# A change to a kernel

A Trainium2 kernel in raw Bass. Each change is traced through the code before it is run; then its result is given, and at the end why.

## The inputs

From the reference program:

~~~python
kernel_name = 'mk_decoder_postln_d1_seqx_r4_3c8a14'
~~~

The reference program's inputs, by name, type and shape:

~~~text
x: float32 [16, 128, 256]
ctx_1024: float32 [16, 128, 256]
L0_attn_wq: float32 [16, 256, 16]
L0_attn_bq: float32 [16, 1, 16]
L0_attn_wk: float32 [16, 256, 16]
L0_attn_bk: float32 [16, 1, 16]
L0_attn_wv: float32 [16, 256, 16]
L0_attn_bv: float32 [16, 1, 16]
L0_attn_wo: float32 [256, 256]
L0_attn_bo: float32 [256]
L0_xattn_w: float32 [256]
L0_xattn_u: float32 [256]
L0_ffn_Wg: float32 [8, 256]
L0_ffn_W1: float32 [8, 256, 1024]
L0_ffn_b1: float32 [8, 1024]
L0_ffn_W2: float32 [8, 1024, 256]
L0_ffn_b2: float32 [8, 256]
~~~

## The kernel

This version passes the check below. Parts that the changes do not touch are left out, as marked.

~~~python
import itertools
from contextlib import ExitStack
import concourse.bass as bass
from concourse import mybir
F32 = mybir.dt.float32
F32R = mybir.dt.float32r
F16 = mybir.dt.float16
BF16 = mybir.dt.bfloat16
ALU = mybir.AluOpType
ACT = mybir.ActivationFunctionType
AX_X = mybir.AxisListType.X
P = 128
EPS = 1e-5
def decoder_layer(nc, x, ctx_in, wq, wk, wv, wo, cols, bv, bo, wg, w1, b1, w2, b2, out):
    B, S, D = x.shape
    E, _, F = w1.shape
    H = 16
    DH = D // H
    C = D // P
    HC = H // C
    HQ = HC // 2
    FC = F // P
    G = FC // 2
    PAIR = 2
    NPAIR = B // PAIR
    TOK = PAIR * S
    BOTH = 2 * TOK
    VW = DH + 1
    TWO = 2 * DH
    QUADS = PAIR * C * 2
    UNITS = PAIR * C
    PW = C * F // G
    assert S == P and C == 2 and DH == 16 and BOTH == 512 and NPAIR * PAIR == B
    assert len(JOIN) == NPAIR
    VISITS = JOIN[-1] + E
    KEPT = range(E, JOIN[-2] + E)
    def active(n):
        return [p for p in range(NPAIR) if JOIN[p] <= n < JOIN[p] + E]
    def ring(n):
        return sorted(active(n), key=lambda p: p % 3)
    def units(n):
        return FC if len(active(n)) == 2 else G
    def plan():
        ups = [(n, u) for n in range(VISITS) for u in range(units(n))]
        lines, downs = [[] for _ in range(VISITS)], 0
        for g, (n, u) in enumerate(ups):
            lines[n].append(("U", n, u))
            while downs + LAG + (ups[downs][1] == 0) <= g:
                lines[n].append(("D",) + ups[downs])
                downs += 1
        return lines[:-1] + [lines[-1] + [("D",) + unit for unit in ups[downs:]]]
    ITEMS = plan()
    LINE = [item for line in ITEMS for item in line]
    LAST_DOWN = [max(i for i, (kind, m, _) in enumerate(LINE) if kind == "D" and m == n) for n in range(VISITS)]
    def table(n):
        if n == 0:
            return FREE_FIRST
        return FREE[len(active(n - 1)) - 1][len(active(n)) - 1]
    def splits(n, k):
        return [(n + d, i, q) for d, i, q in table(n).get(k, []) if n + d < VISITS and n + d not in KEPT]
    def loads(n, k):
        return [(n + d, i, q) for d, i, q in table(n).get(k, []) if n + d in KEPT]
    def up_before(i):
        return [LINE[i - 1][1:]] if i > 0 and LINE[i - 1][0] == "U" else []
    def ended(i):
        return [(n, [p for p in range(NPAIR) if n == JOIN[p] + E - 1]) for n in range(VISITS - 1) if LAST_DOWN[n] == i]
    FIRST_UNIT = list(itertools.accumulate((units(n) for n in range(VISITS)), initial=0))
    FIRST_ITEM = list(itertools.accumulate((len(line) for line in ITEMS), initial=0))
    PIECES = FIRST_PIECES + [piece for n in range(VISITS) for k in range(len(ITEMS[n])) for piece in splits(n, k)]
    EVACUATED = list(itertools.accumulate((PAIR * len(active(n)) for n in range(VISITS)), initial=0))
    def down_banks(n):
        return [n % 2] if len(active(n)) == 1 else [0, 1]
    def freed(n, a):
        users = [m for m in range(n) if down_banks(n)[a] in down_banks(m)]
        return EVACUATED[users[-1]] + PAIR * (down_banks(users[-1]).index(down_banks(n)[a]) + 1) if users else 0
    def last_reader(n, q):
        return FIRST_UNIT[n] + (q + 1) * (units(n) // G) - 1
    def places(p):
        if p == 0:
            return {}
        if p <= len(EARLY):
            return EARLY[p - 1]
        return {s: FIRST_ITEM[JOIN[p]] + at for s, at in STEADY.items()}
    AT = [places(p) for p in range(NPAIR)]
    def steps(item):
        return [(p, s) for p in range(NPAIR) for s, at in AT[p].items() if at == item]
    with ExitStack() as ctx:
        def sb(name, shape, dt=F32):
            return ctx.enter_context(nc.sbuf_tensor(name, shape, dt))
        def sem(name):
            return ctx.enter_context(nc.semaphore(name))
# ... lines 92 to 125 left out
        v_hi, v_mid, v_lo = (v_cat[:, :, :, i * VW:(i + 1) * VW] for i in range(3))
        pv_sum = sb("pv_sum", [P, 2, HC, VW])
        neg_max = sb("neg_max", [P, QUADS, HQ])
        probs = sb("probs", [P, 2, 2, HQ, S])
        pt_hi = sb("pt_hi", [P, 2, 2, HQ, S], F16)
        pt_lo = sb("pt_lo", [P, 2, 2, HQ, S], F16)
        inv_sum = sb("inv_sum", [P, UNITS, HC])
        att = sb("att", [P, PAIR, D])
        att_hi = sb("att_hi", [P, C, PAIR * S], F32R)
        att_lo = sb("att_lo", [P, C, PAIR * S], F32R)
        y1 = sb("y1", [P, PAIR, D])
        spare = sb("spare", [P, 1])
        stats = sb("stats", [P, PAIR, 6])
# ... lines 139 to 174 left out
        up_two = ctx.enter_context(nc.psum_tensor("up_ps", [P, 2, BOTH], F32))
        down_two = ctx.enter_context(nc.psum_tensor("down_ps", [P, 2, 512], F32))
        bank_two = [ctx.enter_context(nc.psum_tensor(f"bank{i}", [P, 2, 512], F32)) for i in range(2)]
# ... lines 178 to 180 left out
        def piece(w, i, q):
            if i == 0:
                return w[:].rearrange("p (c f) -> p c f", c=C)[:, :, q * F // G:(q + 1) * F // G]
            return w[:].rearrange("p (c d) -> p c d", c=FC)[:, q * FC // G:(q + 1) * FC // G, :]
        w_parts = nc.dram_tensor("w_parts", [E, 2, 2, G, P, PW], F32, kind="Internal").ap()
        def by_piece(t, i):
            return t.rearrange("p (c f) -> p c f", c=C if i == 0 else FC // G)
        def raw(m, i):
            return w_raw[:, m % RAW].rearrange("p (c f) -> p c f", c=C if i == 0 else FC // G)
        def turn_of(n):
            return n if n < E else n - len(KEPT)
        def sequence(n, i, q):
            return PIECES.index((n, i, q))
        def by_chunk(t):
            return t.rearrange("p (c n) -> p c n", c=C)
        def by_head(t):
            return t.rearrange("p (h t) -> p h t", h=HQ)
        def by_tile(t):
            return t.rearrange("p (j d) -> p j d", j=PAIR)
        def by_cjt(t):
            return t.rearrange("p (c j t) -> p c j t", c=C, j=PAIR)
# ... lines 202 to 228 left out
        max_ready = sem("max_ready")
        shifted = sem("shifted")
        probs_ready = sem("probs_ready")
        pt_ps = sem("pt_ps")
        pt_hi_ready = sem("pt_hi_ready")
        pt_ready = sem("pt_ready")
        pv_ps = sem("pv_ps")
        pv_summed = sem("pv_summed")
        inv_ready = sem("inv_ready")
        att_ready = sem("att_ready")
        att_t_ps = sem("att_t_ps")
        att_hi_ready = sem("att_hi_ready")
        att_t_ready = sem("att_t_ready")
# ... lines 242 to 292 left out
        CONSTS = 7
        def first(p):
            return p == 0
        def direct(p):
            return p < DIRECT
        def second(p):
            return p == 1
        def head_banks(p):
            if second(p):
                return down_ps[0], down_ps[1], down_ps[0], up_ps[0]
            if first(p):
                return bank[0], bank[2], bank[1], up_ps[0]
            return bank[3], bank[2], bank[1], bank[3]
        def k_chunk(p, c):
            return (bank[2], down_ps[0])[c][:, 0:TOK] if first(p) else by_chunk(head_banks(p)[1])[:, c, :]
        def q_chunk(p, c):
            return (bank[1], down_ps[1])[c][:, 0:TOK] if first(p) else by_chunk(head_banks(p)[2])[:, c, :]
        def chunk_done(p, c):
            return C * p + (c + 1 if first(p) else C)
        def back_bank(b, c):
            return by_chunk(bank[0])[:, c, :] if second(b) else bank[c][:, 0:TOK]
        def logits_bank(b):
            return bank[0] if first(b) else bank[2]
        def gate_banks(b):
            return (down_ps[1], down_ps[1]) if first(b) else (bank[1], bank[3]) if second(b) else (bank[0], bank[0])
        def score_banks(p, u):
            if first(p) and u == 1:
                return up_two, down_two
            if second(p) and u < 2:
                return bank_two[1], down_two
            return bank_two
        def by_tile_head(t, half=0):
            return t[:, :, half * 2 * S:(half + 1) * 2 * S].rearrange("p b (a t) -> p b a t", a=2)
        def half(p, u):
            return u // 3 if first(p) else u % 2
        def turned(p, u):
            return (down_ps, up_ps, up_ps, bank[2:4])[u] if first(p) else bank[2:4] if u % 2 == 0 else bank[0:2]
        def value_bank(p, u):
            return (down_ps[0], down_ps[1], bank[0], bank[1])[u] if first(p) else bank[2 - 2 * (u % 2)]
        def values_by_head(t):
            return t[:].rearrange("p j (h e) -> p j h e", h=H)
        block = ctx.enter_context(nc.Block())
        @block.sync
        def _(sp):
            def load_x(p):
                sp.wait_ge(xt_ps, p)
                sp.wait_ge(x_bo_ready, p)
                sp.dma_start(x_in[:], x[PAIR * p:PAIR * (p + 1)].rearrange("j s d -> s j d")).then_inc(x_loaded, 16)
            def load_ctx(p):
                sp.wait_ge(ctx_t_ps, p)
                sp.dma_start(ctx_sb[:], ctx_in[PAIR * p:PAIR * (p + 1)].rearrange("j s d -> s j d")).then_inc(ctx_loaded, 16)
            def load_piece(m):
                if m >= len(PIECES):
                    return
                n, i, q = PIECES[m]
                if m >= RAW:
                    before, which, part = PIECES[m - RAW]
                    sp.wait_ge((w1_ready, w2_ready)[which], G * turn_of(before) + part + 1)
                if i == 0:
                    src = w1[n % E].rearrange("(c p) f -> p c f", p=P)[:, :, q * F // G:(q + 1) * F // G]
                else:
                    src = w2[n % E].rearrange("(c p) d -> p c d", p=P)[:, q * FC // G:(q + 1) * FC // G, :]
                sp.dma_start(raw(m, i), src).then_inc(raw_loaded[m % RAW], 16)
            def keep(n, i, q):
                sp.wait_ge((w1_ready, w2_ready)[i], G * n + q + 1)
                for part, t in enumerate(((w1_hi, w1_lo), (w2_hi, w2_lo))[i]):
                    sp.dma_start(by_piece(w_parts[n, i, part, q], i), piece(t, i, q).bitcast(F32)).then_inc(kept[i][q], 16)
            def load_kept(n, i, q):
                sp.wait_ge(kept[i][q], 16 * 2 * E)
                sp.wait_ge((up_done, down_done)[i], last_reader(n - 1, q) + 1)
                for part, t in enumerate(((w1_hi, w1_lo), (w2_hi, w2_lo))[i]):
                    sp.dma_start(piece(t, i, q).bitcast(F32), by_piece(w_parts[n % E, i, part, q], i)).then_inc(kept_loaded[i][q], 16)
            def store(p):
                sp.wait_ge(out_ready, p + 1)
                sp.dma_start(out[PAIR * p:PAIR * (p + 1)].rearrange("j s d -> s j d"), acc[:, p % 2]).then_inc(stored, 16)
            sp.dma_start(x_in[:], x[0:PAIR].rearrange("j s d -> s j d")).then_inc(x_loaded, 16)
            for i in PROJECTIONS:
                sp.dma_start(projections[:, i], (wq, wk, wv, wo)[i].rearrange("(c p) d -> p c d", p=P)).then_inc(proj_loaded[i], 16)
            sp.dma_start(bqk[:], cols[:, 0:2, :]).then_inc(cols_loaded, 16)
            sp.dma_start(wu[:], cols[:, 2:4, :]).then_inc(cols_loaded, 16)
            sp.dma_start(bv_all[:], bv.rearrange("(a d) -> a d", a=1).to_broadcast([P, D])).then_inc(bv_loaded, 16)
            for m in range(3):
                load_piece(m)
            sp.dma_start(bo_all[:], bo.rearrange("(a d) -> a d", a=1).to_broadcast([P, D])).then_inc(consts_loaded, 16)
            for c in range(C):
                sp.dma_start(wg_raw[:, c, :], wg[c]).then_inc(consts_loaded, 16)
            sp.dma_start(b1_all[:], b1).then_inc(consts_loaded, 16)
            for i in range(3):
                sp.dma_start(b2_raw[i * E:(i + 1) * E], b2).then_inc(consts_loaded, 16)
            sp.dma_start(ctx_sb[:], ctx_in[0:PAIR].rearrange("j s d -> s j d")).then_inc(ctx_loaded, 16)
            for m in range(3, RAW - 4):
                load_piece(m)
            sp.wait_ge(proj_ready, 4)
            for m in range(RAW - 4, RAW):
                load_piece(m)
            load_x(1)
            for m in range(len(FIRST_PIECES)):
                load_piece(m + RAW)
            for first_piece in FIRST_PIECES:
                keep(*first_piece)
            load_ctx(1)
            for n in range(VISITS):
                for k in range(len(ITEMS[n])):
                    for visit, i, q in splits(n, k):
                        load_piece(sequence(visit, i, q) + RAW)
                    for visit, i, q in splits(n, k):
                        if visit < E:
                            keep(visit, i, q)
                    for visit, i, q in loads(n, k):
                        load_kept(visit, i, q)
# ... lines 403 to 412 left out
            store(NPAIR - 1)
            sp.wait_ge(stored, 16 * NPAIR)
        @block.tensor
        def _(pe):
            def product(ps, hi, lo, rhs_hi, rhs_lo, first=True, last=True):
                nc.tensor.matmul(ps, hi, rhs_hi, start=first, stop=False)
                nc.tensor.matmul(ps, hi, rhs_lo, start=False, stop=False)
                return nc.tensor.matmul(ps, lo, rhs_hi, start=False, stop=last)
            def project(ps, which, c):
                for kc in range(C):
                    cols = slice(c * P, (c + 1) * P)
                    mm = product(ps, proj_hi[:, which, kc, cols], proj_lo[:, which, kc, cols],
                                 xt_hi[:, kc, :], xt_lo[:, kc, :], kc == 0, kc == C - 1)
                return mm
            def project_rows(ps, which, j, rows_hi, rows_lo):
                for kc in range(C):
                    rows = slice(j * S, (j + 1) * S)
                    mm = product(ps, rows_hi[:, kc, rows], rows_lo[:, kc, rows],
                                 proj_hi[:, which, kc, :], proj_lo[:, which, kc, :], kc == 0, kc == C - 1)
                return mm
            def turn(dst, src):
                for c in range(C):
                    for j in range(PAIR):
                        mm = nc.tensor.transpose(dst[:, c, j * S:(j + 1) * S], src[:, j, c * P:(c + 1) * P], ident[:])
                return mm
            def scores(p, u):
                c, j = divmod(u, PAIR)
                rows = slice(j * S, (j + 1) * S)
                if j == 0:
                    pe.wait_ge(kd_ready, C * p + c + 1)
                    pe.wait_ge(q_ready, chunk_done(p, c))
                if u == 2 and not first(p):
                    pe.wait_ge(att_ready, UNITS * p + 2)
                    if second(p - 1):
                        pe.wait_ge(x2_biased, p)
                if first(p) and u == 1:
                    pe.wait_ge(k_rest_ready, C)
                    pe.wait_ge(q_ready, C)
                    pe.wait_ge(v_step, 1)
                if first(p) and u == 2:
                    pe.wait_ge(probs_ready, 2)
                for last, (q, k) in enumerate(((q_hi, 0), (q_hi, 1), (q_lo, 0))):
                    for r in range(HC // 2):
                        at = slice(r * TWO, (r + 1) * TWO)
                        mm = nc.tensor.matmul(by_tile_head(score_banks(p, u)[r // 2], half(p, u))[:, r % 2], q[at, c, rows],
                                              kd[at, k, c, :, rows], start=last == 0, stop=last == 2)
                        if last == 2 and r % 2:
                            mm.then_inc(scores_ps, 1)
            def turn_probs(p, u):
                if first(p) and u == 0:
                    pe.wait_ge(probs_ready, 4)
                if first(p) and u == 2:
                    pe.wait_ge(pt_ready, 4)
                if first(p) and u == 3:
                    pe.wait_ge(probs_ready, QUADS)
                if not first(p) and u % 2 == 0:
                    if direct(p):
                        pe.wait_ge(probs_ready, QUADS * p + 2 * u + 4)
                    else:
                        pe.wait_ge(shifted, QUADS * (p - DIRECT) + 2 * u + 4)
                if second(p) and u == 1:
                    pe.wait_ge(route_step, 1)
                for i in range(2):
                    g = 2 * u + i
                    pe.wait_ge(probs_ready, QUADS * p + (g + 1))
                    for h in range(HQ):
                        mm = nc.tensor.transpose(by_head(turned(p, u)[i])[:, h, :], probs[:, u % 2, i, h, :], ident[:])
                    mm.then_inc(pt_ps, 1)
            def weigh_values(p, u):
                c, j = divmod(u, PAIR)
                if u == 0:
                    pe.wait_ge(v_step, 5 * (p + 1))
                if first(p) and u >= 2:
                    pe.wait_ge(probs_ready, QUADS)
                for i in range(2):
                    pe.wait_ge(pt_ready, QUADS * p + (2 * u + i + 1))
                    for h in range(HQ):
                        slot = i * HQ + h
                        ps = value_bank(p, u)[:, slot * 3 * VW:(slot + 1) * 3 * VW]
                        head = c * HC + i * HQ + h
                        hi, lo = pt_hi[:, u % 2, i, h, :], pt_lo[:, u % 2, i, h, :]
                        nc.tensor.matmul(ps, hi, v_cat[:, j, head, :], start=True, stop=False, skip_group_check=True)
                        mm = nc.tensor.matmul(ps[:, 0:2 * VW], lo, v_cat[:, j, head, 0:2 * VW], start=False, stop=True,
                                              skip_group_check=True)
                    mm.then_inc(pv_ps, 1)
            def attend(p, s):
                x_ps, k_bank, q_bank, v_bank = head_banks(p)
                if s == X:
                    pe.wait_ge(x_loaded, 16 * (p + 1))
                    if second(p):
                        pe.wait_ge(att_ready, 1)
                    if p > 1:
                        pe.wait_ge(y1_sum, p)
# ... lines 506 to 526 left out
                        pe.wait_ge(route_step, 5 * (p - 1) + 1)
                    if p > 2:
                        pe.wait_ge(x2_biased, p)
                for u in range(UNITS):
                    if s == SCORES[u]:
                        scores(p, u)
                    if s == TURN[u]:
                        turn_probs(p, u)
                    if s == VALUES[u]:
                        weigh_values(p, u)
                if s == ATT:
                    pe.wait_ge(att_ready, UNITS * (p + 1))
                    turn(by_chunk(bank[2]), att).then_inc(att_t_ps, 1)
                if s == WO:
# ... lines 541 to 557 left out
            def route(b, part):
# ... lines 559 to 574 left out
                            nc.tensor.matmul(ps, x2t_hi[:, kc, b % 3, rows], wg_both[:, kc].rearrange("p k e -> p (k e)"),
                                             start=kc == 0, stop=False, skip_group_check=True)
                            mm = nc.tensor.matmul(ps[:, 0:E], x2t_lo[:, kc, b % 3, rows], wg_both[:, kc, 0, :],
                                                  start=False, stop=kc == C - 1, skip_group_check=True)
                    mm.then_inc(logits_ps, 1)
                if part == 4:
                    pe.wait_ge(gate_all_ready, b + 1)
                    for t in range(PAIR):
                        mm = nc.tensor.transpose(gate_banks(b)[0][0:3 * E, t * S:(t + 1) * S],
                                                 gate_all[:, t].rearrange("p k e -> p (k e)").bitcast(F32), ident[:])
                    mm.then_inc(gate_t_ps, 1)
                if part == 5:
                    pe.wait_ge(gate_t_ready, b + 1)
# ... lines 588 to 592 left out
            def tokens(t, kc, n):
                at = [p % 3 for p in ring(n)]
                if len(at) == 1:
                    return t[:, kc, at[0], :]
                return t[:, kc, at[0]:at[1] + 1:at[1] - at[0], :]
            def weights(n, i, q):
                if n in KEPT:
                    pe.wait_ge(kept_loaded[i][q], 16 * 2 * (n - E + 1))
                else:
                    pe.wait_ge((w1_ready, w2_ready)[i], G * turn_of(n) + q + 1)
# ... lines 603 to 646 left out
            def idle_ones(times):
                for _ in range(times):
                    nc.tensor.matmul(bank[1][:, 0:S], ones[:], ones[:], start=True, stop=True)
            def idle_products(ps, times):
                for _ in range(times):
                    nc.tensor.matmul(ps, proj_hi[:, 0, 0, 0:P], proj_hi[:, 0].rearrange("p c d -> p (c d)"), start=True, stop=True)
# ... lines 653 to 685 left out
        def _(act):
            def copy_k(p, c):
                act.wait_ge(k_ps, chunk_done(p, c))
                nc.scalar.activation(k_both[:, 0, c, :].bitcast(F32R), k_chunk(p, c), ACT.Identity, bias=bqk[:, 1, c:c + 1]).then_inc(k_hi_ready, 1)
            def copy_q(p, c):
                act.wait_ge(q_ps, chunk_done(p, c))
                nc.scalar.activation(q_hi[:, c, :], q_chunk(p, c), ACT.Identity, bias=bq_scaled[:, c:c + 1]).then_inc(q_hi_ready, 1)
            def attend(p, s):
                x_ps = head_banks(p)[0]
                if s == X:
                    act.wait_ge(xt_ps, p + 1)
                    nc.scalar.activation(xt_hi[:], by_chunk(x_ps), ACT.Copy).then_inc(xt_hi_ready, 1)
                for c in range(C):
                    if s == K_COPY:
# ... lines 700 to 702 left out
                    if s == DIAGONAL[c] and second(p):
                        act.wait_ge(k_rest_ready, C * (p + 1))
                        for a in range(2):
                            i = nc.scalar.activation(kd[:, :, c, a, :], k_both[:, :, c, :], ACT.Copy, scale=parity[:, a:a + 1])
                        i.then_inc(kd_ready, 1)
                for u in range(UNITS):
                    if s == EXPS[u] and direct(p):
                        for i in range(2):
                            g = 2 * u + i
                            act.wait_ge(max_ready, QUADS * p + g + (1 if u % 2 or first(p) and u == 0 else 3))
                            if u >= 2:
                                act.wait_ge(pt_ps, QUADS * p + (g - 3))
                            for h in range(HQ):
                                a = nc.scalar.activation(probs[:, u % 2, i, h, :], by_tile_head(score_banks(p, u)[i], half(p, u))[:, h // 2, h % 2],
                                                         ACT.Exp, bias=neg_max[:, g, h:h + 1])
                            a.then_inc(probs_ready, 1)
                    if s == EXPS[u] and not direct(p):
                        for i in range(2):
                            act.wait_ge(shifted, QUADS * (p - DIRECT) + (2 * u + i + 1))
                            nc.scalar.activation(probs[:, u % 2, i], probs[:, u % 2, i], ACT.Exp).then_inc(probs_ready, 1)
                    if s == TURN[u]:
                        for i in range(2):
                            g = 2 * u + i
                            act.wait_ge(pt_ps, QUADS * p + (g + 1))
                            if u > 1:
                                act.wait_ge(pv_ps, QUADS * p + (g - 3))
                            nc.scalar.activation(pt_hi[:, u % 2, i], by_head(turned(p, u)[i]), ACT.Copy).then_inc(pt_hi_ready, 1)
                if s == ATT:
                    act.wait_ge(att_t_ps, p + 1)
                    nc.scalar.activation(att_hi[:], by_chunk(bank[2]), ACT.Copy).then_inc(att_hi_ready, 1)
                if s == CTX:
                    act.wait_ge(ctx_t_ps, p + 1)
                    nc.scalar.activation(ctx_t[:], by_cjt(bank[1]), ACT.Copy).then_inc(ctx_t_ready, 1)
                if s == XEXP:
                    act.wait_ge(y1t_ps, p + 1)
                    k = by_cjt(bank[0])
                    nc.scalar.activation(inc_b[:, :, :, 2:S], k[:, :, :, 1:S - 1], ACT.Exp, scale=-1.0).then_inc(exp_minus_ready, 1)
# ... lines 740 to 743 left out
            def route(b, part):
                if part == 0:
                    if second(b):
                        act.wait_ge(x2t_ps, C * (b + 1))
                        nc.scalar.activation(x2t_hi[:, :, b % 3, :], by_chunk(bank[0]), ACT.Copy).then_inc(x2t_hi_ready, C)
                    for c in range(0 if second(b) else C):
                        act.wait_ge(x2t_ps, C * b + (c + 1))
                        nc.scalar.activation(x2t_hi[:, c, b % 3, :], bank[c][:, 0:TOK], ACT.Copy).then_inc(x2t_hi_ready, 1)
                if part == 3:
                    act.wait_ge(route_step, 5 * b + 3)
                    nc.scalar.activation(route_exps[:], logits[:], ACT.Exp).then_inc(route_exp, 1)
                if part == 4:
                    act.wait_ge(gate_t_ps, b + 1)
                    nc.scalar.activation(gate_t[:], gate_banks(b)[0][0:3 * E, 0:TOK], ACT.Copy).then_inc(gate_t_ready, 1)
            def hidden_hi(n, u):
                unit = FIRST_UNIT[n] + u
                act.wait_ge(gelu_done, unit + 1)
                if unit >= HALF:
                    act.wait_ge(down_done, unit - HALF + 1)
                nc.scalar.activation(h_hi[:, unit % HALF, :], h_all[:, unit % HALL, :], ACT.Copy).then_inc(h_hi_ready, 1)
            def hidden(n, u):
                unit, e = FIRST_UNIT[n] + u, n % E
                act.wait_ge(up_done, unit + 1)
                if unit >= HALL:
                    act.wait_ge(h_ready, unit - HALL + 1)
                for k in range(FC // units(n)):
                    col, wide = e * FC + u * FC // units(n) + k, BOTH * units(n) // FC
                    a = nc.scalar.activation(h_all[:, unit % HALL, k * wide:(k + 1) * wide],
                                             up_ps[unit % 2][:, k * wide:(k + 1) * wide],
                                             ACT.Gelu_apprx_tanh, bias=b1_all[:, col:col + 1])
                a.then_inc(gelu_done, 1)
            def split_hi(n, i, q):
                m = sequence(n, i, q)
                act.wait_ge(raw_loaded[m % RAW], 16 * (m // RAW + 1))
                if i == 1 and n > 0:
                    act.wait_ge(down_done, last_reader(n - 1, q) + 1)
                if 0 < n < E:
                    act.wait_ge(kept[i][q], 16 * 2 * n)
                nc.scalar.activation(piece((w1_hi, w2_hi)[i], i, q), raw(m, i), ACT.Copy)\
                    .then_inc((w1_hi_ready, w2_hi_ready)[i], 1)
            def split_projection(i):
                act.wait_ge(proj_loaded[i], 16)
                nc.scalar.activation(proj_hi[:, i], projections[:, i], ACT.Copy, scale=PROJ_SCALE[i]).then_inc(proj_hi_ready, 1)
# ... lines 787 to 831 left out
        def _(dve):
            def low(dst, src, hi):
                return nc.vector.tensor_tensor(dst, src, hi.bitcast(F32), ALU.subtract)
            def moments_of(src, which, step, base):
                tiles = len(src)
                for j in range(tiles):
                    i = nc.vector.bn_stats(stats[:, j, :], src[j])
                i.then_inc(step, 1)
                dve.wait_ge(step, 2 * base + 1)
                for j in range(tiles):
                    i = nc.vector.bn_aggr(moments[:, which, j, :], stats[:, j, :])
                i.then_inc(step, 1)
            def norm(src, dst, which, rstd_done, base):
                dve.wait_ge(rstd_done, base + 1)
                for j in range(len(src)):
                    i = nc.vector.tensor_scalar(dst[j], src[j], moments[:, which, j, 0:1], rstd[:, which, j:j + 1],
                                                ALU.subtract, ALU.mult)
                return i
            def rest(dst, src, bias, hi):
                return nc.vector.scalar_tensor_tensor(out=dst, in0=src, scalar=bias, in1=hi.bitcast(F32), op0=ALU.add, op1=ALU.subtract)
            def low_k(p, c):
                dve.wait_ge(k_hi_ready, chunk_done(p, c))
                rest(k_both[:, 1, c, :], k_chunk(p, c), bqk[:, 1, c:c + 1], k_both[:, 0, c, :]).then_inc(k_rest_ready, 1)
            def low_q(p, c):
                dve.wait_ge(q_hi_ready, chunk_done(p, c))
                rest(q_lo[:, c, :], q_chunk(p, c), bq_scaled[:, c:c + 1], q_hi[:, c, :]).then_inc(q_ready, 1)
            def diagonal(p, c):
                dve.wait_ge(k_rest_ready, C * p + c + 1)
                for a in range(2):
                    i = nc.vector.tensor_scalar(kd[:, :, c, a, :], k_both[:, :, c, :], parity[:, a:a + 1], None, ALU.mult)
                i.then_inc(kd_ready, 1)
            def scan(i, state, inc):
                for c in range(C):
                    for j in range(PAIR):
                        o = nc.vector.tensor_tensor_scan(state[:, c, j, :], decay_row[:, i, c, :], inc[:, c, j, :],
                                                         0.0, ALU.mult, ALU.add)
                return o
            def attend(p, s):
# ... lines 870 to 887 left out
                for u in range(UNITS):
                    c, j = divmod(u, PAIR)
                    if s == SHIFT[u]:
                        for i in range(2):
                            g = 2 * u + i
                            dve.wait_ge(scores_ps, QUADS * p + (g + 1 if first(p) and u < 2 else 4 * (u // 2) + 4))
                            nc.vector.tensor_reduce(neg_max[:, g, :].rearrange("p (b a) -> p b a", b=2),
                                                    by_tile_head(score_banks(p, u)[i], half(p, u)), AX_X, ALU.max, negate=True).then_inc(max_ready, 1)
                        for i in range(0 if direct(p) else 2):
                            g = 2 * u + i
                            dve.wait_ge(max_ready, QUADS * p + (g + 1))
                            if u >= 2:
                                dve.wait_ge(pt_ps, QUADS * p + (g - 3))
                            nc.vector.tensor_tensor(probs[:, u % 2, i].rearrange("p (b a) t -> p b a t", b=2),
                                                    by_tile_head(score_banks(p, u)[i], half(p, u)),
                                                    neg_max[:, g, :].rearrange("p (b a o) -> p b a o", b=2, o=1).to_broadcast([P, 2, 2, S]),
                                                    ALU.add).then_inc(shifted, 1)
                    if s == TURN[u]:
                        for i in range(2):
                            g = 2 * u + i
                            dve.wait_ge(pt_hi_ready, QUADS * p + (g + 1))
                            nc.vector.tensor_tensor(pt_lo[:, u % 2, i], by_head(turned(p, u)[i]), pt_hi[:, u % 2, i], ALU.subtract)\
                                .then_inc(pt_ready, 1)
                    if s == VALUES[u]:
                        dve.wait_ge(pv_ps, QUADS * p + (2 * u + 2))
                        parts = value_bank(p, u)[:, 0:HC * 3 * VW].rearrange("p (h k e) -> p h e k", h=HC, k=3)
                        rows = pv_sum[:, u % 2]
                        nc.vector.tensor_reduce(rows, parts, AX_X, ALU.add).then_inc(pv_summed, 1)
                        dve.wait_ge(pv_summed, UNITS * p + (u + 1))
                        nc.vector.reciprocal(inv_sum[:, u, :], rows[:, :, DH]).then_inc(inv_ready, 1)
                        dve.wait_ge(inv_ready, UNITS * p + (u + 1))
                        nc.vector.tensor_tensor(att[:, j, c * P:(c + 1) * P].rearrange("p (h e) -> p h e", h=HC), rows[:, :, 0:DH],
                                                inv_sum[:, u, :].rearrange("p (h a) -> p h a", a=1).to_broadcast([P, HC, DH]),
                                                ALU.mult).then_inc(att_ready, 1)
                if s == ATT:
                    dve.wait_ge(att_hi_ready, p + 1)
# ... lines 924 to 965 left out
            def over_experts(v):
                return v[:].rearrange("p (t a) -> p t a", a=1).to_broadcast([P, PAIR, E])
# ... lines 968 to 1000 left out
            def hidden_lo(n, u):
                unit = FIRST_UNIT[n] + u
                dve.wait_ge(h_hi_ready, unit + 1)
                low(h_lo[:, unit % HALF, :], h_all[:, unit % HALL, :], h_hi[:, unit % HALF, :]).then_inc(h_ready, 1)
            def add_expert(n):
                dve.wait_ge(down_done, FIRST_UNIT[n + 1])
                for a, p in enumerate(ring(n)):
                    if n == JOIN[p]:
                        dve.wait_ge(x2_biased, p + 1)
                        if p >= 2:
                            dve.wait_ge(stored, 16 * (p - 1))
                    for t in range(PAIR):
                        nc.vector.scalar_tensor_tensor(out=acc[:, p % 2, t, :], in0=by_tile(down_ps[down_banks(n)[a]])[:, t, :],
                                                       scalar=gate[:, p % 3, t, n % E:n % E + 1],
                                                       in1=x2_all[:, p % 2, t, :] if n == JOIN[p] else acc[:, p % 2, t, :],
                                                       op0=ALU.mult, op1=ALU.add).then_inc(added, 1)
            def split_lo(n, i, q):
                m = sequence(n, i, q)
                dve.wait_ge((w1_hi_ready, w2_hi_ready)[i], G * turn_of(n) + q + 1)
                low(piece((w1_lo, w2_lo)[i], i, q), raw(m, i), piece((w1_hi, w2_hi)[i], i, q))\
                    .then_inc((w1_ready, w2_ready)[i], 1)
            def finish(p, part):
                tiles = [acc[:, p % 2, t] for t in range(PAIR)]
                if part == 0:
                    dve.wait_ge(added, EVACUATED[JOIN[p] + E])
                    moments_of(tiles, 2, ln3_step, p)
                else:
                    norm(tiles, tiles, 2, ln3_rstd, p).then_inc(out_ready, 1)
            def split_projection(i):
                dve.wait_ge(proj_hi_ready, PROJECTIONS.index(i) + 1)
                nc.vector.scalar_tensor_tensor(out=proj_lo[:, i], in0=projections[:, i], scalar=PROJ_SCALE[i],
                                               in1=proj_hi[:, i].bitcast(F32), op0=ALU.mult, op1=ALU.subtract).then_inc(proj_ready, 1)
# ... lines 1033 to 1085 left out
        def _(pool):
            def root(which, tiles, step, eps_done, rstd_done, base):
                pool.wait_ge(step, 2 * base + 2)
                nc.gpsimd.tensor_tensor(var_eps[:, which, 0:tiles], moments[:, which, 0:tiles, 1], eps_row[:, 0:tiles],
                                        ALU.add).then_inc(eps_done, 1)
                pool.wait_ge(eps_done, base + 1)
                nc.gpsimd.tensor_tensor(rstd[:, which, 0:tiles], var_eps[:, which, 0:tiles], power[:, 0:tiles],
                                        ALU.pow).then_inc(rstd_done, 1)
# ... lines 1094 to 1116 left out
            def split_lo(n, i, q):
                m = sequence(n, i, q)
                pool.wait_ge((w1_hi_ready, w2_hi_ready)[i], G * n + q + 1)
                nc.gpsimd.tensor_tensor(piece((w1_lo, w2_lo)[i], i, q), raw(m, i), piece((w1_hi, w2_hi)[i], i, q).bitcast(F32),
                                        ALU.subtract).then_inc((w1_ready, w2_ready)[i], 1)
            def finish(b):
                root(2, PAIR, ln3_step, ln3_eps, ln3_rstd, b)
# ... lines 1124 to 1155 left out
 R_TURN, R_LOGITS, R_MAX, R_GATE, R_GATE_T, R_BIAS, K_LOW_1, Q_LOW_1) = range(53)
DIAGONAL = (DIAG_0, DIAG_1)
SCORES, SHIFT = (S_0, S_1, S_2, S_3), (M_0, M_1, M_2, M_3)
EXPS, TURN, VALUES = (E_0, E_1, E_2, E_3), (T_0, T_1, T_2, T_3), (W_0, W_1, W_2, W_3)
RECUR = (REC_0, REC_1, REC_2, REC_3)
ROUTE = (R_TURN, R_LOGITS, R_MAX, R_GATE, R_GATE_T, R_BIAS)
JOIN = (0, 5, 9, 13, 17, 21, 25, 29)
STEADY = {X: -66, X_LOW: -65, X_BIAS: -65, QK: -63, K_COPY: -63, Q_COPY: -63, K_LOW: -62, DIAG_0: -62, Q_LOW: -61, V: -60,
          V_ADD: -59, V_SPLIT: -58, S_0: -57, M_0: -57, S_1: -57, M_1: -57, DIAG_1: -53, E_0: -52, E_1: -52, T_0: -49, T_1: -48, W_0: -45, W_1: -43,
          S_2: -41, M_2: -41, S_3: -41, M_3: -41, E_2: -36, E_3: -36, T_2: -33, T_3: -32, W_2: -29, W_3: -27,
          ATT: -24, CTX: -23, WO: -21, NORM1: -19, Y1: -18, XEXP: -18, REC_0: -18, REC_1: -16, REC_2: -14, REC_3: -13,
          BACK: -9, NORM2: -7, R_TURN: -5, R_LOGITS: -3, R_MAX: -2, R_GATE: 0, R_GATE_T: 3, R_BIAS: 5}
EARLY = [
    {E_0: 3, E_1: 3, X_BIAS: 6, T_0: 7, T_1: 8, W_0: 10, W_1: 11, S_2: 13, M_2: 13, S_3: 13, M_3: 13, E_2: 15, E_3: 15, T_2: 17, T_3: 18, W_2: 20, W_3: 21,
     ATT: 22, CTX: 22, WO: 23, NORM1: 25, Y1: 26, XEXP: 26, REC_0: 27, REC_1: 28, REC_2: 29, REC_3: 29, BACK: 31, NORM2: 32, R_TURN: 34,
     R_LOGITS: 36, R_MAX: 37, R_GATE: 41, R_GATE_T: 50, R_BIAS: 51},
    {X: 25, X_LOW: 26, X_BIAS: 27, QK: 29, K_COPY: 29, Q_COPY: 29, K_LOW: 30, Q_LOW: 32, DIAG_0: 33, V: 32, V_ADD: 35, V_SPLIT: 36,
     S_0: 38, M_0: 38, S_1: 38, M_1: 38, DIAG_1: 40, E_0: 41, E_1: 41, T_0: 44, T_1: 45, W_0: 48, W_1: 49, S_2: 53, M_2: 53, S_3: 53, M_3: 53, E_2: 57, E_3: 57,
     T_2: 60, T_3: 61, W_2: 64, W_3: 65, ATT: 68, CTX: 69, WO: 71, NORM1: 73, Y1: 76, XEXP: 76, REC_0: 76, REC_1: 77, REC_2: 79,
     REC_3: 80, BACK: 84, NORM2: 85, R_TURN: 87, R_LOGITS: 89, R_MAX: 90, R_GATE: 91, R_GATE_T: 95, R_BIAS: 97}]
LAG = 3
HALL, HALF, RAW = 3, 4, 12
NORM3_AFTER, STORE_AFTER = 3, 5
FIRST_PIECES = [(0, 0, 0), (0, 0, 1), (0, 0, 2), (0, 0, 3), (0, 1, 0), (0, 1, 1), (0, 1, 2)]
FREE_FIRST = {0: [(0, 1, 3)], 1: [(1, 0, 0)], 2: [(1, 0, 1)], 3: [(1, 0, 2)]}
FREE = [[{0: [(0, 0, 3)], 1: [(1, 0, 0)], 2: [(0, 1, 0)], 3: [(0, 1, 1)], 4: [(1, 0, 1)], 5: [(0, 1, 2)], 6: [(1, 0, 2)],
# ... lines 1182 to 1187 left out
FIRST_PE = ([(0, s) for s in (X, QK, V, S_0, S_1, S_2, S_3, T_0, T_1, W_0, T_2, W_1, T_3, W_2)]
            + [(1, X), (0, W_3), (0, ATT), (0, CTX), (0, WO), (1, QK), (0, Y1), (1, V), (0, BACK), (1, S_0), (1, S_1), (0, R_TURN)])
FIRST_ACT = ([(0, s) for s in (K_COPY, V, E_0, E_1, T_0, E_2, T_1, E_3, T_2, T_3)]
             + [(1, X), (0, ATT), (0, CTX), (1, K_COPY), (0, XEXP), (1, Q_COPY), (1, DIAG_0), (1, DIAG_1), (0, R_TURN)])
FIRST_DVE = ([(0, s) for s in (K_LOW, DIAG_0, Q_LOW, K_LOW_1, Q_LOW_1, DIAG_1, V_ADD, M_0, M_1, M_2, M_3, T_0, T_1, W_0, W_1, T_2, T_3, W_2)]
             + [(0, W_3), (1, X_LOW), (0, ATT), (0, WO), (0, NORM1), (1, K_LOW), (0, REC_0), (0, REC_1), (0, REC_2), (0, REC_3), (1, V_ADD),
                (0, BACK), (1, Q_LOW), (0, NORM2), (0, R_TURN), (1, M_0), (1, M_1)])
FIRST_POOL = [(0, V_SPLIT), (0, X_BIAS), (0, WO), (0, BACK), (1, V_SPLIT)]
FIRST_ROUTE = {0: [1], 1: [2], 3: [3], 8: [4], 10: [5]}
FIRST_SPLIT = {(0, V): [(0, 0), (0, 1), (0, 2)], (0, T_3): [(0, 3), (1, 0), (1, 1), (1, 2)]}
FIRST_SPLIT_LOW = {(0, X_BIAS): [(0, 0), (0, 1), (0, 2), (0, 3), (1, 0), (1, 1), (1, 2)]}
SETUP_AT = ATT
DIRECT = 1
PROJECTIONS = (1, 0, 2, 3)
PROJ_SCALE = (0.25, 1.0, 1.0, 1.0)
MASKS = 6
DVE_SETUP = 4
def kernel(**inputs):
# ... lines 1206 to 1209 left out
    D = a["x"].shape[2]
    E, F = a["ffn_b1"].shape
# ... lines 1212 to 1224 left out
    for name, v in laid.items():
        arrays[f"in_{name}_dram"] = _np.ascontiguousarray(v)
        args.append(nc.dram_tensor(f"in_{name}_dram", v.shape, mybir.dt.from_np(v.dtype), kind="ExternalInput").ap())
    out = nc.dram_tensor("out_dram", a["x"].shape, F32, kind="ExternalOutput").ap()
# ... lines 1229 to 1231 left out
~~~

## The check

Each version is built for the chip and then run in the instruction-level simulator with its race detector on. The run must end, and the outputs must be finite and agree with the reference within bounds. A version can fail by a data race, a semaphore race, a deadlock, NaN or inf, wrong values, a read of memory that it has not written, or a refusal by the build. The simulator fills memory that was never written with NaN and refuses most reads of bytes that still belong to an earlier tile.

## Change 1, to the kernel above

~~~diff
--- before.py
+++ after.py
@@ -129,6 +129,8 @@
         probs = sb("probs", [P, 2, 2, HQ, S])
         pt_hi = sb("pt_hi", [P, 2, 2, HQ, S], F16)
         pt_lo = sb("pt_lo", [P, 2, 2, HQ, S], F16)
+        p_hi = sb("p_hi", [P, 2, 2, HQ, S], F16)
+        p_lo = sb("p_lo", [P, 2, 2, HQ, S], F16)
         inv_sum = sb("inv_sum", [P, UNITS, HC])
         att = sb("att", [P, PAIR, D])
         att_hi = sb("att_hi", [P, C, PAIR * S], F32R)
@@ -232,6 +234,9 @@
         pt_ps = sem("pt_ps")
         pt_hi_ready = sem("pt_hi_ready")
         pt_ready = sem("pt_ready")
+        p_hi_ready = sem("p_hi_ready")
+        p_lo_ready = sem("p_lo_ready")
+        pt_loaded = [sem(f"pt_loaded{i}") for i in range(2)]
         pv_ps = sem("pv_ps")
         pv_summed = sem("pv_summed")
         inv_ready = sem("inv_ready")
@@ -297,6 +302,10 @@
             return p < DIRECT
         def second(p):
             return p == 1
+        def by_dma(p):
+            return p >= 2
+        def turns(p):
+            return UNITS * (p - 2)
         def head_banks(p):
             if second(p):
                 return down_ps[0], down_ps[1], down_ps[0], up_ps[0]
@@ -362,6 +371,15 @@
                 sp.wait_ge((up_done, down_done)[i], last_reader(n - 1, q) + 1)
                 for part, t in enumerate(((w1_hi, w1_lo), (w2_hi, w2_lo))[i]):
                     sp.dma_start(piece(t, i, q).bitcast(F32), by_piece(w_parts[n % E, i, part, q], i)).then_inc(kept_loaded[i][q], 16)
+            def turn_probs(p, u):
+                if u >= 2:
+                    sp.wait_ge(pv_ps, QUADS * p + 2 * (u - 1))
+                sp.wait_ge(p_hi_ready, turns(p) + u + 1)
+                sp.dma_start_transpose(pt_hi[:, u % 2].rearrange("p i h t -> p (i h) t"),
+                                       p_hi[:, u % 2].rearrange("p i h t -> p (i h t)")).then_inc(pt_loaded[u % 2], 16)
+                sp.wait_ge(p_lo_ready, turns(p) + u + 1)
+                sp.dma_start_transpose(pt_lo[:, u % 2].rearrange("p i h t -> p (i h) t"),
+                                       p_lo[:, u % 2].rearrange("p i h t -> p (i h t)")).then_inc(pt_loaded[u % 2], 16)
             def store(p):
                 sp.wait_ge(out_ready, p + 1)
                 sp.dma_start(out[PAIR * p:PAIR * (p + 1)].rearrange("j s d -> s j d"), acc[:, p % 2]).then_inc(stored, 16)
@@ -393,6 +411,9 @@
             load_ctx(1)
             for n in range(VISITS):
                 for k in range(len(ITEMS[n])):
+                    for p, s in steps(FIRST_ITEM[n] + k):
+                        if s in TURN and by_dma(p):
+                            turn_probs(p, TURN.index(s))
                     for visit, i, q in splits(n, k):
                         load_piece(sequence(visit, i, q) + RAW)
                     for visit, i, q in splits(n, k):
@@ -441,8 +462,11 @@
                 if j == 0:
                     pe.wait_ge(kd_ready, C * p + c + 1)
                     pe.wait_ge(q_ready, chunk_done(p, c))
+                if u == 2 and second(p):
+                    pe.wait_ge(att_ready, UNITS * p + 2)
+                if u == 2 and by_dma(p):
+                    pe.wait_ge(shifted, QUADS * (p - DIRECT) + 4)
                 if u == 2 and not first(p):
-                    pe.wait_ge(att_ready, UNITS * p + 2)
                     if second(p - 1):
                         pe.wait_ge(x2_biased, p)
                 if first(p) and u == 1:
@@ -484,8 +508,15 @@
                     pe.wait_ge(v_step, 5 * (p + 1))
                 if first(p) and u >= 2:
                     pe.wait_ge(probs_ready, QUADS)
+                if by_dma(p):
+                    if u == 0:
+                        pe.wait_ge(shifted, QUADS * (p - DIRECT + 1))
+                    if u >= 2:
+                        pe.wait_ge(att_ready, UNITS * p + (u - 1))
+                    pe.wait_ge(pt_loaded[u % 2], 32 * ((turns(p) + u) // 2 + 1))
                 for i in range(2):
-                    pe.wait_ge(pt_ready, QUADS * p + (2 * u + i + 1))
+                    if not by_dma(p):
+                        pe.wait_ge(pt_ready, QUADS * p + (2 * u + i + 1))
                     for h in range(HQ):
                         slot = i * HQ + h
                         ps = value_bank(p, u)[:, slot * 3 * VW:(slot + 1) * 3 * VW]
@@ -530,7 +561,7 @@
                 for u in range(UNITS):
                     if s == SCORES[u]:
                         scores(p, u)
-                    if s == TURN[u]:
+                    if s == TURN[u] and not by_dma(p):
                         turn_probs(p, u)
                     if s == VALUES[u]:
                         weigh_values(p, u)
@@ -578,6 +609,8 @@
                                                   start=False, stop=kc == C - 1, skip_group_check=True)
                     mm.then_inc(logits_ps, 1)
                 if part == 4:
+                    if second(b):
+                        pe.wait_ge(shifted, QUADS * (b + 1 - DIRECT) + 4)
                     pe.wait_ge(gate_all_ready, b + 1)
                     for t in range(PAIR):
                         mm = nc.tensor.transpose(gate_banks(b)[0][0:3 * E, t * S:(t + 1) * S],
@@ -720,7 +753,13 @@
                         for i in range(2):
                             act.wait_ge(shifted, QUADS * (p - DIRECT) + (2 * u + i + 1))
                             nc.scalar.activation(probs[:, u % 2, i], probs[:, u % 2, i], ACT.Exp).then_inc(probs_ready, 1)
-                    if s == TURN[u]:
+                    if s == TURN[u] and by_dma(p):
+                        for i in range(2):
+                            act.wait_ge(probs_ready, QUADS * p + (2 * u + i + 1))
+                        if turns(p) + u > 1:
+                            act.wait_ge(pt_loaded[u % 2], 32 * ((turns(p) + u) // 2))
+                        nc.scalar.activation(p_hi[:, u % 2], probs[:, u % 2], ACT.Copy).then_inc(p_hi_ready, 1)
+                    if s == TURN[u] and not by_dma(p):
                         for i in range(2):
                             g = 2 * u + i
                             act.wait_ge(pt_ps, QUADS * p + (g + 1))
@@ -896,13 +935,18 @@
                         for i in range(0 if direct(p) else 2):
                             g = 2 * u + i
                             dve.wait_ge(max_ready, QUADS * p + (g + 1))
-                            if u >= 2:
+                            if u >= 2 and not by_dma(p):
                                 dve.wait_ge(pt_ps, QUADS * p + (g - 3))
+                            if u >= 2 and by_dma(p):
+                                dve.wait_ge(p_lo_ready, turns(p) + u - 1)
                             nc.vector.tensor_tensor(probs[:, u % 2, i].rearrange("p (b a) t -> p b a t", b=2),
                                                     by_tile_head(score_banks(p, u)[i], half(p, u)),
                                                     neg_max[:, g, :].rearrange("p (b a o) -> p b a o", b=2, o=1).to_broadcast([P, 2, 2, S]),
                                                     ALU.add).then_inc(shifted, 1)
-                    if s == TURN[u]:
+                    if s == TURN[u] and by_dma(p):
+                        dve.wait_ge(p_hi_ready, turns(p) + u + 1)
+                        nc.vector.tensor_tensor(p_lo[:, u % 2], probs[:, u % 2], p_hi[:, u % 2], ALU.subtract).then_inc(p_lo_ready, 1)
+                    if s == TURN[u] and not by_dma(p):
                         for i in range(2):
                             g = 2 * u + i
                             dve.wait_ge(pt_hi_ready, QUADS * p + (g + 1))
@@ -1161,17 +1205,17 @@
 ROUTE = (R_TURN, R_LOGITS, R_MAX, R_GATE, R_GATE_T, R_BIAS)
 JOIN = (0, 5, 9, 13, 17, 21, 25, 29)
 STEADY = {X: -66, X_LOW: -65, X_BIAS: -65, QK: -63, K_COPY: -63, Q_COPY: -63, K_LOW: -62, DIAG_0: -62, Q_LOW: -61, V: -60,
-          V_ADD: -59, V_SPLIT: -58, S_0: -57, M_0: -57, S_1: -57, M_1: -57, DIAG_1: -53, E_0: -52, E_1: -52, T_0: -49, T_1: -48, W_0: -45, W_1: -43,
-          S_2: -41, M_2: -41, S_3: -41, M_3: -41, E_2: -36, E_3: -36, T_2: -33, T_3: -32, W_2: -29, W_3: -27,
+          V_ADD: -59, V_SPLIT: -58, S_0: -57, M_0: -57, S_1: -57, M_1: -57, DIAG_1: -53, E_0: -52, E_1: -52, T_0: -50, T_1: -48,
+          S_2: -43, S_3: -43, M_2: -42, M_3: -41, E_2: -38, E_3: -38, T_2: -36, W_0: -36, W_1: -35, T_3: -34, W_2: -30, W_3: -27,
           ATT: -24, CTX: -23, WO: -21, NORM1: -19, Y1: -18, XEXP: -18, REC_0: -18, REC_1: -16, REC_2: -14, REC_3: -13,
           BACK: -9, NORM2: -7, R_TURN: -5, R_LOGITS: -3, R_MAX: -2, R_GATE: 0, R_GATE_T: 3, R_BIAS: 5}
 EARLY = [
     {E_0: 3, E_1: 3, X_BIAS: 6, T_0: 7, T_1: 8, W_0: 10, W_1: 11, S_2: 13, M_2: 13, S_3: 13, M_3: 13, E_2: 15, E_3: 15, T_2: 17, T_3: 18, W_2: 20, W_3: 21,
      ATT: 22, CTX: 22, WO: 23, NORM1: 25, Y1: 26, XEXP: 26, REC_0: 27, REC_1: 28, REC_2: 29, REC_3: 29, BACK: 31, NORM2: 32, R_TURN: 34,
-     R_LOGITS: 36, R_MAX: 37, R_GATE: 41, R_GATE_T: 50, R_BIAS: 51},
+     R_LOGITS: 36, R_MAX: 37, R_GATE: 41, R_GATE_T: 45, R_BIAS: 47},
     {X: 25, X_LOW: 26, X_BIAS: 27, QK: 29, K_COPY: 29, Q_COPY: 29, K_LOW: 30, Q_LOW: 32, DIAG_0: 33, V: 32, V_ADD: 35, V_SPLIT: 36,
-     S_0: 38, M_0: 38, S_1: 38, M_1: 38, DIAG_1: 40, E_0: 41, E_1: 41, T_0: 44, T_1: 45, W_0: 48, W_1: 49, S_2: 53, M_2: 53, S_3: 53, M_3: 53, E_2: 57, E_3: 57,
-     T_2: 60, T_3: 61, W_2: 64, W_3: 65, ATT: 68, CTX: 69, WO: 71, NORM1: 73, Y1: 76, XEXP: 76, REC_0: 76, REC_1: 77, REC_2: 79,
+     S_0: 38, M_0: 38, S_1: 38, M_1: 38, DIAG_1: 40, E_0: 41, E_1: 41, T_0: 43, T_1: 45, S_2: 49, M_2: 49, S_3: 49, M_3: 50, W_0: 54, E_2: 54, E_3: 54, W_1: 55, T_2: 56,
+     T_3: 58, W_2: 62, W_3: 65, ATT: 68, CTX: 69, WO: 71, NORM1: 73, Y1: 76, XEXP: 76, REC_0: 76, REC_1: 77, REC_2: 79,
      REC_3: 80, BACK: 84, NORM2: 85, R_TURN: 87, R_LOGITS: 89, R_MAX: 90, R_GATE: 91, R_GATE_T: 95, R_BIAS: 97}]
 LAG = 3
 HALL, HALF, RAW = 3, 4, 12
~~~

### Trace

1. The diff in order.
- SBUF: `p_hi`, `p_lo`, F16 `[P, 2, 2, HQ, S]`.
- Semaphores: `p_hi_ready`, `p_lo_ready`, `pt_loaded[0..1]`. Helpers: `by_dma(p)` is p >= 2, `turns(p)` is 4(p-2).
- SP: `turn_probs` issues two transposing DMAs per unit into `pt_hi[:, u % 2]` and `pt_lo[:, u % 2]`, called in the item loop.
- PE: the `scores` wait at u == 2 changes from `att_ready` to `shifted` for p >= 2. `weigh_values` gets new waits; its probability transposes are skipped for p >= 2. Route part 4 of pair 1 waits on `shifted`.
- ACT: one copy to `p_hi` per unit. DVE: one subtract to `p_lo` per unit, and the shift's reuse wait moves to `p_lo_ready`.
- Schedules: `STEADY`, `R_GATE_T`/`R_BIAS` of `EARLY[0]`, and `EARLY[1]`.

2. Shapes. D = 256, C = 2, HC = 8, HQ = 4, QUADS = 8, UNITS = 4. Each new buffer is 2·2·4·128·2 = 4096 bytes, so growth is 8 KiB per partition. Several allocations are left out, so the total cannot be formed, nor can the semaphore total.

3. Is the transpose legal and correctly laid out? Source: `p_hi[:, u % 2]` as [128, 1024]. Destination: `p (i h) t` as [128, 8, 128]. The wanted result is `pt[t, ih, q] = p[q, ih*128 + t]`, which eight 128-column blocks give. The Trainium skill's DMA page requires a 2-byte dtype, an SBUF destination, a partition count that is a multiple of 16, 32-byte alignment and an issue from SP or ACT. F16, 128 partitions, a 2048-byte slot offset and SP satisfy the visible ones. How the builder takes the three-dimensional destination cannot be seen. Every transpose shown is on SP, so the warning about two transposing streams is not met in printed code.

4. Are the `pt_loaded` counts sound when hi and lo share one semaphore? Each unit adds 32. For p = 2, u = 0: PE waits 32·(0//2+1) = 32. For u = 2 it waits 64, for p = 3, u = 0: 32·(4//2+1) = 96; for p = 7, u = 3: 32·(23//2+1) = 384, and slot 1 receives 12 units·32 = 384. Could a later unit fill an earlier count? ACT for running unit 2 waits `pt_loaded[0]` 32 before raising `p_hi_ready`, and SP waits that before the next hi DMA. Thus no two units are in flight on one semaphore. A wait for the full 32 needs both DMAs whole.

5. Reuse of `p_hi` and `p_lo`. The ACT copy at unit 2 overwrites slot 0. Its wait for 32 proves the hi DMA and the lo DMA finished; the lo DMA followed `p_lo_ready`, so DVE has finished reading `p_hi`. DVE then writes `p_lo` only after `p_hi_ready`, which carries the same proof. For p = 3, u = 0 the guard `turns(p) + u > 1` is true and waits 64, the count after p = 2, u = 2. Closed.

6. Reuse of `probs`. The shift at u = 2 waits `p_lo_ready >= turns(p) + 1`, the subtract of u = 0, which itself followed the ACT copy. At the next pair's u = 0, DVE has already waited `p_hi_ready` for old u = 2, and its wait on `pv_ps` at old W_2 proves its own subtract complete, through PE's wait on `pt_loaded` and SP's on `p_lo_ready`. At p = 2 after p = 1, DVE's old TURN wait on `pt_hi_ready` followed `pt_ps`, so PE's reads are over. ACT's in-place Exp is followed by its own wait on `probs_ready` for both i before the copy; DVE reads after `p_hi_ready`.

7. Reuse of `pt_hi`/`pt_lo`. For u >= 2, SP waits `pv_ps >= 8p + 2(u-1)`: u = 2 gives 8p+2, unit 0's values. For u < 2 there is no `pv_ps` wait. Can pair p's last values still be reading? SP waits `p_hi_ready`, whose chain is ACT copy, Exp, `shifted`, DVE, `scores_ps`, PE `scores(p+1, 0)`. PE has W_3 of pair 1 at 21 and S_0 of pair 2 at 38. In steady state pairs are 4 visits of 16 items apart, so W_3 at -27 precedes the next S_0 at -57+64 = 7. The skill's tensor page says matmuls complete in program order. Ordered.

8. PSUM in the new order. For p >= 2, scores occupy all of `bank_two`, half u % 2. S_2 now comes before W_0. `shifted >= 8(p-1)+4` proves both DVE reads of u = 0 and 1 (maximum and add) are over. M_2 waits `scores_ps` 8p+8, so PE has also finished S_3 in the same banks. W_0 writes bank[2] and waits `shifted >= 8p`, i.e. all eight of pair p. W_1 writes bank[0] later on PE. W_2 waits `att_ready` 4p+1 and W_3 waits 4p+2, so each value bank has been reduced before it is overwritten. DVE reads one value bank while PE may write the other.

9. Pair 1's gate in the gap. Part 4 at item 45 writes bank[1], where pair 2's first scores sit. It waits `shifted >= 8·(1+1-1)+4 = 12`: pair 1 supplies 8, pair 2's M_0 and M_1 at 38 supply four. Part 5 at 47 uses bank[3]. S_2 of pair 2 at 49 still waits `x2_biased >= 2`. The bias lines are partly left out, but the kept `second(p - 1)` wait comes before any new score. No collision shown.

10. Removed increments. `pt_ps`, `pt_hi_ready` and `pt_ready` stop at pair 1. Printed waits on them for p >= 2: the shift's (replaced), `weigh_values` (guarded), ACT and DVE TURN (guarded). ACT's dropped `pv_ps` wait moved to SP. None left in printed lines.

11. Can the queues lock?
- Steady: M_0/M_1 -57, T_0 -50, T_1 -48, S_2/S_3 -43, M_2 -42, M_3 -41, E_2 -38, T_2/W_0 -36, W_1 -35, T_3 -34, W_2 -30, W_3 -27.
- M_2 needs T_0's subtract; ACT's T_2 needs SP's T_0 transfers. SP's T_2 needs PE's W_0, which needs T_0's transfer and M_3. SP's T_3 needs W_1; W_2 needs SP's T_2; W_3 needs T_3.
- At -36 DVE meets T_2 before W_0 by dictionary order; T_2 waits only on ACT's T_2, which does not need W_0.
- `EARLY[1]`: T_0 43, T_1 45, S_2 49, M_3 50, W_0 54, W_1 55, T_2 56, T_3 58, W_2 62, the same direction. PE at 45 waits for shifts traced at 38.
- SP blocks on W_0 before that item's weight loads. PE's earlier items need loads issued at earlier items; part of the tables and SP lines 403 to 412 are left out, so this closes only for printed parts.

12. Values. hi is an F16 copy of probs and lo the F16 remainder, the same split as before taken before the transpose instead of after, so precision is unchanged. DVE's mixed F32/F16 subtract matches the former pattern with both inputs now in SBUF at partition 0. For p >= 2, `probs` passes through no PE transpose.

13. No fault was found. Residual risks, in order: the builder's handling of the transposing DMA or space, then an unseen wait. The riskiest access is the DMA write of `pt_hi` at u = 0 without a `pv_ps` wait, closed by `sp.wait_ge(p_hi_ready, turns(p) + u + 1)` through the scores of the new pair. The forecast is a pass.

Verdict before the run: it passes the check (chance of passing: 77 in 100).

### Result

The version passed the check. It also gave the right result on a Trainium2 chip.

## Why change 1 passed

A near version failed with a semaphore race:

~~~text
SemaphoreRace: PE (I-2834) waits for semaphore $138 pt_loaded >= 32, which can be met by SP (I-335) (incremented it to 16), SP (I-337) (incremented it to 32) and also by SP (I-349) (incremented it to 48), SP (I-351) (incremented it to 64): on hardware the wait may pass after either.
~~~

From that version to this one:

~~~diff
--- before.py
+++ after.py
@@ -237,5 +237,5 @@
         p_hi_ready = sem("p_hi_ready")
         p_lo_ready = sem("p_lo_ready")
-        pt_loaded = sem("pt_loaded")
+        pt_loaded = [sem(f"pt_loaded{i}") for i in range(2)]
         pv_ps = sem("pv_ps")
         pv_summed = sem("pv_summed")
@@ -377,8 +377,8 @@
                 sp.wait_ge(p_hi_ready, turns(p) + u + 1)
                 sp.dma_start_transpose(pt_hi[:, u % 2].rearrange("p i h t -> p (i h) t"),
-                                       p_hi[:, u % 2].rearrange("p i h t -> p (i h t)")).then_inc(pt_loaded, 16)
+                                       p_hi[:, u % 2].rearrange("p i h t -> p (i h t)")).then_inc(pt_loaded[u % 2], 16)
                 sp.wait_ge(p_lo_ready, turns(p) + u + 1)
                 sp.dma_start_transpose(pt_lo[:, u % 2].rearrange("p i h t -> p (i h) t"),
-                                       p_lo[:, u % 2].rearrange("p i h t -> p (i h t)")).then_inc(pt_loaded, 16)
+                                       p_lo[:, u % 2].rearrange("p i h t -> p (i h t)")).then_inc(pt_loaded[u % 2], 16)
             def store(p):
                 sp.wait_ge(out_ready, p + 1)
@@ -514,5 +514,5 @@
                     if u >= 2:
                         pe.wait_ge(att_ready, UNITS * p + (u - 1))
-                    pe.wait_ge(pt_loaded, 32 * (turns(p) + u + 1))
+                    pe.wait_ge(pt_loaded[u % 2], 32 * ((turns(p) + u) // 2 + 1))
                 for i in range(2):
                     if not by_dma(p):
@@ -758,5 +758,5 @@
                             act.wait_ge(probs_ready, QUADS * p + (2 * u + i + 1))
                         if turns(p) + u > 1:
-                            act.wait_ge(pt_loaded, 32 * (turns(p) + u - 1))
+                            act.wait_ge(pt_loaded[u % 2], 32 * ((turns(p) + u) // 2))
                         nc.scalar.activation(p_hi[:, u % 2], probs[:, u % 2], ACT.Copy).then_inc(p_hi_ready, 1)
                     if s == TURN[u] and not by_dma(p):
~~~

The easiest place to break was the completion count of the transposes. For pair 2, ACT copies units 0 and 1 with no `pt_loaded` wait, since `turns(p) + u > 1` is false for both, and SP waits for no earlier transfer to land. The four transposes of the two units can therefore be in flight together.

The near version put all four on one `pt_loaded`. The message shows PE waiting for 32 while four SP increments, to 16, 32, 48 and 64, can meet it. By the rule on the Trainium skill's DMA page, two DMAs in flight that share a semaphore can fill each other's count, because each of up to 16 engines posts its own increment. Unit 1's shares could release `weigh_values` before unit 0's `pt_hi` or `pt_lo` had landed.

Here `.then_inc(pt_loaded[u % 2], 16)` separates the two slots. Within a slot, `act.wait_ge(pt_loaded[u % 2], 32 * ((turns(p) + u) // 2))` holds unit 2's copy until 32, and so its `p_hi_ready` and SP's next transfer. Both transposes of one unit still share a semaphore, but PE waits for their whole sum: 32 for unit 0, 64 for unit 2. The message and the code agree on this.

The trace in hindsight. The forecast was right. Step 4 decided it: it asked whether a later unit could fill an earlier count, and closed that with ACT's wait. Its 32, 64, 96 and 384 recount correctly, with 12 units of 32 on slot 1. Step 7's "4 visits of 16 items" rests on E, which is 8 by the printed shape of `L0_ffn_W1`; G = 4 follows from the piece lists. Step 9 rested on left-out bias lines, step 11 on left-out SP lines and tables, and steps 2 and 3 left space and the builder's handling of the three-dimensional destination open. The pass settles the build, the space and the absence of a deadlock; the chip run settles that the transposed layout gives right values. Step 13 named the `pt_hi` overwrite as riskiest, though the near fault lay in the count.

To carry over. When DMAs into alternating slots replace engine work, check whether transfers of two units can be in flight on one semaphore. Give each slot its own, and check that the next unit's transfer on that slot cannot start before the previous full count has been waited for.
